# A change to a kernel

A Trainium2 kernel in raw Bass. Each change is traced through the code before it is run; then its result is given, and at the end why.

## The inputs

From the reference program:

~~~python
kernel_name = 'mk_perceiver_d1_seqx_r8_c32f46'
~~~

The reference program's inputs, by name, type and shape:

~~~text
x: float32 [128, 32, 128]
ctx_1024: float32 [128, 257, 128]
mask_Bx1x1xS2_if1: int32 [128, 1, 1, 257]
L0_xattn_Wq: float32 [128, 128]
L0_xattn_bq: float32 [128]
L0_xattn_Wk: float32 [128, 128]
L0_xattn_bk: float32 [128]
L0_xattn_Wv: float32 [128, 128]
L0_xattn_bv: float32 [128]
L0_xattn_Wo: float32 [128, 128]
L0_xattn_bo: float32 [128]
L0_attn_W_qkv: float32 [128, 384]
L0_attn_b_qkv: float32 [384]
L0_attn_W_out: float32 [128, 128]
L0_attn_b_out: float32 [128]
L0_ffn_router_w: float32 [4, 128, 4]
L0_ffn_router_b: float32 [4, 4]
L0_ffn_ln_g: float32 [4, 4, 128]
L0_ffn_ln_b: float32 [4, 4, 128]
L0_ffn_w1: float32 [4, 4, 128, 512]
L0_ffn_b1: float32 [4, 4, 512]
L0_ffn_w2: float32 [4, 4, 512, 128]
L0_ffn_b2: float32 [4, 4, 128]
~~~

## The kernel

This version passes the check below. Parts that the changes do not touch are left out, as marked.

~~~python
import struct
from contextlib import ExitStack
import concourse.bass as bass
from concourse import mybir
F32 = mybir.dt.float32
F16 = mybir.dt.float16
I32 = mybir.dt.int32
ALU = mybir.AluOpType
ACT = mybir.ActivationFunctionType
AX = mybir.AxisListType
P = 128
D = 128
H = 16
DH = D // H
G = 4
GH = H // G
GD = GH * DH
SQ = 32
# ... lines 19 to 22 left out
def wait(eng, sem, value):
    if not isinstance(value, int) or value > 0:
        eng.wait_ge(sem, value)
# ... lines 26 to 42 left out
RSTD_STEPS = 12
def inverse_deviation(dve, seed, rstd, work, tmp, var, done, base):
    newton(dve, rstd, work, tmp, done, emit_rstd(dve, seed, rstd, work, var, done, base))
    dve.wait_ge(done, base + RSTD_STEPS)
def build(nc, x, ctx, mask, Wq, bq, Wk, bk, Wv, bv, Wo, bo, W_qkv, b_qkv, W_out, b_out,
          router_w, router_b, ln_g, ln_b, w1, b1, w2, b2, out):
    B, _, _ = x.shape
    SK = ctx.shape[1]
    KM = SK - 1
    KC = KM // P
    T = B * SQ
    NT = T // P
    PB = P // SQ
# ... lines 56 to 61 left out
    with ExitStack() as whole:
        def sb(scope, name, shape, dt):
            return scope.enter_context(nc.sbuf_tensor(name, shape, dt))
        def sem(name):
            return whole.enter_context(nc.semaphore(name))
        pair = [whole.enter_context(nc.psum_tensor(f"pair{i}", [P, 1024], F32)) for i in range(4)]
        bank = [pair[i // 2][:, 512 * (i % 2):512 * (i % 2) + 512] for i in range(8)]
        xs = sb(whole, "xs", [P, NT, D], F32)
        ident = sb(whole, "ident", [P, P], F32)
        ident16 = sb(whole, "ident16", [P, P], F16)
        seed = sb(whole, "seed", [P, 2, NT], I32)
# ... lines 73 to 79 left out
        CW = 16 * (4 + 2 * GH)
        boutR = sb(whole, "boutR", [P, D], F32)
        st2 = sb(whole, "st2", [P, NT, 6], F32)
        c_w, c_st = sem("c_w"), sem("c_st")
        PARTS = 3
        NROW = PARTS * GD
        NB4 = 4 * PB
        mv2 = sb(whole, "mv2", [P, NT, 2], F32)
        rs2, rw2, rt2, nb2 = (sb(whole, f"rs2_{i}", [P, NT], F32) for i in range(4))
        xm = sb(whole, "xm", [P, 4, D], F32)
        xmT = sb(whole, "xmT", [P, 4 * P], F32)
# ... lines 91 to 97 stand in the diff
        k2_d = nc.dram_tensor("k2_parts_dram", [2, G, GD, PARTS, 4 * P], F16, kind="Internal").ap()
        v2_d = nc.dram_tensor("v2_dram", [2, NB4, SQ, D], F32, kind="Internal").ap()
        c_ln, c_xm = sem("c_ln"), sem("c_xm")
        c_xT, c_xTc, c_pq, c_pv = sem("c_xT"), sem("c_xTc"), sem("c_pq"), sem("c_pv")
        c_hi, c_lo, c_vn = sem("c_hi"), sem("c_lo"), sem("c_vn")
# ... lines 103 to 107 left out
        def blocks_first(t):
            return t.rearrange("p (b q) -> p q b", q=SQ)
# ... lines 110 to 124 left out
        def place_queries_keys(sp, m2):
            rows = DH * PARTS
# ... lines 127 to 137 left out
        KROW, SROW = NROW + 1, NROW + 2
# ... lines 139 to 221 left out
        RB, TB = pair[0], pair[1]
        WB, OB, MB = bank[4:6], bank[6], bank[7]
        OW = 2 * H * DE
        LB = OB[:, OW:OW + G * PB]
# ... lines 226 to 911 left out
        L, E, _, F = w1.shape
        FC = F // P
        LE = L * E
        SHIFT = 2
        w1p = sb(whole, "w1p", [P, LE + SHIFT, 2, F], F16)
        w2p = sb(whole, "w2p", [P, LE + SHIFT, 2, FC, D], F16)
        w1f = w1p[:, :, :, :].rearrange("p x s f -> p (x s f)").bitcast(F32).rearrange("p (x f) -> p x f", f=F)
        w2f = w2p[:, :, :, :, :].rearrange("p x s c h -> p (x s c h)").bitcast(F32).rearrange("p (x f) -> p x f", f=F)
        rwf = sb(whole, "rwf", [P, L, E], F32)
        rows = sb(whole, "rows", [P, P], F32)
# ... lines 922 to 927 stand in the diff
            qkh = [qkh[0], [sb(S, f"qkh1{k}", [P, 4 * P], F16) for k in range(2)]]
            qkl = [qkl[0], [sb(S, f"qkl1{k}", [P, 4 * P], F16) for k in range(2)]]
            vn = [vn[0], sb(S, "vn1", [P, 4, D], F32)]
            Q2 = [Q2[0], sb(S, "Q2_1", [NROW, G, GH, SQ, NB4], F16)]
            K2 = [K2[0], sb(S, "K2_1", [NROW, G, 4 * P], F16)]
            V2 = [V2[0], sb(S, "V2_1", [P, NB4, G, GD], F32)]
            dif = [sb(S, f"dif{i}", [P, PB, G, SQ], F32) for i in range(2)]
            mx2 = [sb(S, f"mx2_{i}", [P, PB, G], F32) for i in range(2)]
            sm2 = [sb(S, f"sm2_{i}", [P, PB, G], F32) for i in range(4)]
            rc2 = [sb(S, f"rc2_{i}", [P, PB, G], F32) for i in range(4)]
            pr = [sb(S, f"pr{i}", [P, PB, G, SQ], F32) for i in range(4)]
            pT = [sb(S, f"pT{i}", [P, PB * P], F32) for i in range(2)]
# ... lines 940 to 945 stand in the diff
            c_tr, c_trc, c_o, c_oc, c_on, c_oT, c_y, c_yr = (sem("c_tr"), sem("c_trc"), sem("c_o"), sem("c_oc"),
                                                             sem("c_on"), sem("c_oT"), sem("c_y"), sem("c_yr"))
            WRN = 16 * 2 * PARTS
            class Step:
                def __init__(self, it, c):
                    self.it, self.c, self.s = it, c, 2 * it + c
                def block(self, k):
                    b = Tokens4(self.it, self.c + k)
                    return b if not isinstance(b.n, int) or 0 <= b.n < NBLK else None
                def fresh(self, k):
                    b = self.block(k)
                    return b if b and not (isinstance(b.n, int) and b.n == 0) else None
# ... lines 958 to 979 left out
            with nc.Block() as block:
                @block.sync
                def _(sp):
                    sp.wait_ge(c_pool, 1)
                    sp.dma_start(rows[0:LE, :], ln_g.rearrange("l e h -> (l e) h")).then_inc(e_row, 16)
                    sp.dma_start(rows[32:32 + LE, :], ln_b.rearrange("l e h -> (l e) h")).then_inc(e_row, 16)
                    sp.dma_start(rows[64:64 + LE * FC, :], b1.rearrange("l e (c f) -> (l e c) f", f=P)).then_inc(e_row, 16)
                    sp.dma_start(rwf[:, :, :], router_w.rearrange("l h e -> h l e")).then_inc(e_small, 16)
                    sp.dma_start(rbR[:, :, :].rearrange("p l e -> p (l e)"),
                                 router_b.rearrange("(a l) e -> a (l e)", a=1).broadcast_to((P, LE))).then_inc(e_small, 16)
                    for r in (0, 32):
                        sp.dma_start(b2f[r:r + LE, :], b2.rearrange("l e h -> (l e) h")).then_inc(e_small, 16)
                    w1_rows = w1.rearrange("l e h f -> h (l e) f")
                    w2_rows = w2.rearrange("l e (c f) h -> f (l e c) h", f=P)
                    def step(st):
                        f, new = st.block(2), st.fresh(2)
                        v = st.fresh(1)
                        if v:
                            wait(sp, c_o, 4 * (v.n - 1))
                            sp.wait_ge(c_pool, 3)
                            sp.wait_ge(c_vw[v.m2], 16 * (v.d2 + 1))
                            place_values(sp, v.m2)
                        if new:
                            for k in range(2):
                                write_queries_keys(sp, f.n, f.d2, f.m2, k)
                            write_values(sp, f.n, f.m2)
                            sp.wait_ge(c_pool, 3)
                            sp.wait_ge(c_wr[f.m2], WRN * (f.d2 + 1))
                            wait(sp, c_s, 4 * f.n - 4)
                            place_queries_keys(sp, f.m2)
                        if f:
                            n = LE // NBLK
                            own = bass.ds(n * f.n + SHIFT, n)
                            sp.dma_start(w1f[:, own, :], w1_rows[:, bass.ds(n * f.n, n), :]).then_inc(e_w, 16)
                            sp.dma_start(w2f[:, own, :].rearrange("p x (c h) -> p (x c) h", c=FC),
                                         w2_rows[:, bass.ds(FC * n * f.n, FC * n), :]).then_inc(e_w, 16)
                    blocks(step)(sp)
                    sp.wait_ge(e_row, 48)
                    sp.wait_ge(e_small, 64)
                    sp.wait_ge(e_w, 16 * 2 * NBLK)
# ... lines 1020 to 1025 stand in the diff
                    def step(st):
                        f = st.block(2)
                        for w in range(4):
                            sc, nm, tr, pv, ot, y = side_by_side(st, w)
                            if f and w == 0:
                                pool.wait_ge(c_wm, 3)
                                wait(pool, c_on, GH * (4 * st.s - 1))
                                pool.wait_ge(c_xm, 4 * f.n + 4)
                                blk = bass.ds(4 * f.n, 4)
                                pool.tensor_tensor(xs[:, blk, :], xs[:, blk, :], boutR[:, :].unsqueeze(1).broadcast_to((P, 4, D)),
                                                   ALU.add).then_inc(c_bias, 1)
                            if pv is not None:
                                i, r = (w + 1) % 2, (w - 1) % 4
                                pool.wait_ge(c_rc, pv + 1)
                                pool.wait_ge(c_oc, pv + 1)
                                pool.wait_ge(c_bias, f.n + 1 if f else NBLK)
                                wait(pool, c_oT, pv - 1)
                                for h in range(GH):
                                    own = slice(SQ * h, SQ * (h + 1))
                                    pool.tensor_tensor(on2[i][own, :, :, :], of[i][own, :, :, h, :],
# ... lines 1046 to 1051 stand in the diff
                    def step(st):
# ... lines 1053 to 1058 stand in the diff
                            if f and w in (1, 2):
                                k = w - 1
                                act.wait_ge(c_pq, 2 * f.n + w)
                                wait(act, c_wr[f.m2], WRN * f.d2)
# ... lines 1063 to 1066 left out
                                act.activation(out, src, ACT.Identity, bias=bqk_c[:, k:k + 1]).then_inc(c_hi, 1)
                            if f and w == 3:
                                act.wait_ge(c_pv, f.n + 1)
                                wait(act, c_vw[f.m2], 16 * f.d2)
                                act.activation(vn[f.m2][:, :, :], bank[0][:, :].rearrange("p (t c) -> p t c", t=4),
                                               ACT.Copy).then_inc(c_vn, 1)
                            if w == 3 and st.block(3):
# ... lines 1074 to 1077 left out
                                for k in range(4):
                                    t = bass.ds(4 * b.n + k, 1)
                                    act.activation(xm[:, k, :], xs[:, t, :].rearrange("p a c -> p (a c)"), ACT.Identity,
                                                   scale=rs2[:, t], bias=nb2[:, t]).then_inc(c_xm, 1)
# ... lines 1082 to 1091 left out
                            if sc is not None:
                                i = (w + 2) % 4
                                act.wait_ge(c_dif, sc + 1)
                                wait(act, c_tr, sc - 3)
                                act.activation(pr[i][:, :, :, :], dif[w % 2][:, :, :, :], ACT.Exp).then_inc(c_exp, 1)
                    blocks(step)(act)
                @block.vector
                def _(dve):
                    def prepare():
                        dve.wait_ge(c_st, NT)
                        dve.bn_aggr(mv2[:, NT - 1, :], st2[:, NT - 1, :]).then_inc(c_ln, 1)
                        dve.wait_ge(c_ln, NT + RSTD_STEPS + 1)
# ... lines 1104 to 1113 stand in the diff
                                dve.wait_ge(c_s, sc + 1)
                                dve.tensor_reduce(mx2[i][:, :, :], sv, AX.X, ALU.max).then_inc(c_mx, 1)
                                dve.wait_ge(c_mx, sc + 1)
                                wait(dve, c_exp, sc - 1)
                                dve.tensor_tensor(dif[i][:, :, :, :], sv, mx2[i][:, :, :].unsqueeze(3).broadcast_to((P, PB, G, SQ)),
                                                  ALU.subtract).then_inc(c_dif, 1)
# ... lines 1120 to 1133 left out
                            if ot is not None:
                                dve.wait_ge(c_on, GH * (ot + 1))
                                wait(dve, c_y, ot - 1)
                                dve.transpose(out=oT2[w % 2][:, :, :].rearrange("p b q -> p (b q)"),
                                              in_=on2[w % 2][:, :, :, :].rearrange("p b g d -> p (b g d)")).then_inc(c_oT, 1)
                            if y is not None:
                                dve.wait_ge(c_y, y + 1)
                                dve.wait_ge(c_bias, (st.block(0) if w == 3 else st.block(-1)).n + 1)
                                dve.tensor_tensor(xs[:, bass.ds(y, 1), :], bank[7][:, 0:D].unsqueeze(1),
                                                  xs[:, bass.ds(y, 1), :], ALU.add).then_inc(c_yr, 1)
                                dve.wait_ge(c_yr, y + 1)
# ... lines 1145 to 1156 stand in the diff
                                if w == 2:
                                    pe.wait_ge(c_qk[m], 16 * (GH + 1) * (bl.d2 + 1))
                                wait(pe, c_dif, sc - 1)
                                t = (w + 2) % 4
                                for b in range(PB):
                                    for g in range(G):
                                        last = pe.matmul(bank[2 + w % 2][:, (b * G + g) * SQ:(b * G + g + 1) * SQ],
                                                         Q2[m][:, g, :, :, t * PB + b].rearrange("k h q -> k (h q)"),
                                                         K2[m][:, g, (t * PB + b) * SQ:(t * PB + b + 1) * SQ], start=True, stop=True)
                                last.then_inc(c_s, 1)
                            if f and w == 0:
                                wait(pe, c_vn, f.n)
                                pe.wait_ge(c_xm, 4 * f.n + 4)
                                for k in range(4):
                                    last = pe.transpose(bank[0][:, k * P:(k + 1) * P], xm[:, k, :], ident[:, :])
# ... lines 1172 to 1176 left out
                            if f and w == 3:
                                for k in range(4):
                                    last = pe.matmul(bank[0][:, k * D:(k + 1) * D], xmT[:, k * P:(k + 1) * P], Wqkv[:, 2 * D:E3],
                                                     start=True, stop=True)
                                last.then_inc(c_pv, 1)
                            if tr is not None:
                                pe.wait_ge(c_exp, tr + 1)
                                wait(pe, c_trc, tr - 1)
                                for b in range(PB):
                                    last = pe.transpose(bank[4 + w % 2][:, b * P:(b + 1) * P],
# ... lines 1187 to 1193 left out
                            if pv is not None:
                                bl = st.block((w - 1) // 4)
# ... lines 1196 to 1199 left out
                                wait(pe, c_oc, pv)
                                t = (w - 1) % 4
                                for b in range(PB):
                                    last = pe.matmul(bank[6][:, b * P:(b + 1) * P],
                                                     pT[(w + 1) % 2][:, b * P:(b + 1) * P],
# ... lines 1205 to 1328 stand in the diff
            mv4 = [sb(S, f"mv4_{i}", [P, 4, 2], F32) for i in range(2)]
            rs4 = [sb(S, f"rs4_{i}", [P, 4], F32) for i in range(2)]
            rw4 = [sb(S, f"rw4_{i}", [P, 4], F32) for i in range(2)]
            rt4, sd4 = (sb(S, f"rt4_{i}", [P, 4], F32) for i in range(2))
# ... lines 1333 to 1335 left out
            lg, lc, sL, z, th, sel, sel2, rank = (sb(S, n, [P, 4, E], F32)
# ... lines 1337 to 1339 left out
            gt, ge = (sb(S, n, [P, 4, E, E], F32) for n in ("gt", "ge"))
# ... lines 1341 to 1348 left out
            LNS = 8 + RSTD_STEPS
# ... lines 1350 to 1353 left out
            RSTEPS = 14
# ... lines 1355 to 1408 left out
            with nc.Block() as block:
                @block.sync
                def _(sp):
                    for b in range(NBLK):
                        sp.wait_ge(d_acc, ACC0 + 4 * E * (LAST + b + 1))
                        sp.dma_start(out_tiles[:, 4 * b:4 * b + 4, :], hs[:, 4 * b:4 * b + 4, :]).then_inc(o_out, 16)
                    sp.wait_ge(o_out, 16 * NBLK)
                @block.gpsimd
                def _(pool):
                    def unit(u, v, f, third, e, final):
                        if u:
                            h = FC // 2
                            pool.wait_ge(d_hi, 2 * u.n + 1)
                            wait(pool, d_y, u.n - 1)
                            pool.tensor_tensor(gl[u.m2][:, 0:h, :], gf[u.m2][:, 0:h, :], gh[u.m2][:, 0:h, :],
                                               ALU.subtract).then_inc(d_loP, 1)
                    steps(pool, unit)
                @block.scalar
                def _(act):
                    def unit(u, v, f, third, e, final):
                        if u:
                            for c in range(FC):
                                act.wait_ge(d_h, FC * u.n + c + 1)
                                if c == 0:
                                    wait(act, d_loP, u.n - 1)
                                    wait(act, d_loD, u.n - 1)
                                act.activation(gf[u.m2][:, c, :], hb[c][:, :], ACT.Gelu, scale=1.0 / WS,
                                               bias=b1c[:, u.step.expert(u.e), c]).then_inc(d_g, 1)
                                if c % 2 == 1:
                                    wait(act, d_y, u.n - 1)
                                    act.wait_ge(d_g, FC * u.n + c + 1)
                                    act.activation(gh[u.m2][:, c - 1:c + 1, :], gf[u.m2][:, c - 1:c + 1, :],
                                                   ACT.Copy).then_inc(d_hi, 1)
                        if f and e == 1:
                            act.wait_ge(d_xT, f.n + 1)
                            wait(act, d_h, FC * E * (f.n - 1))
                            act.activation(xh[f.m2][:, :], tbk[:, :], ACT.Copy).then_inc(d_xh, 1)
# ... lines 1446 to 1451 stand in the diff
                    def deviations(f):
                        base = LNS * f.n
                        mv, rs, rw = mv4[f.m2], rs4[f.m2], rw4[f.m2]
                        dve.wait_ge(d_acc, 4 * E * f.n + 4 * E)
                        for k in range(4):
                            dve.bn_stats(st4[:, k, :], hs[:, f.tile(k), :].rearrange("p a c -> p (a c)")).then_inc(d_ln, 1)
                        dve.wait_ge(d_ln, base + 4)
                        dve.memset(turn[:, :], 0.0)
                        for k in range(4):
                            dve.bn_aggr(mv[:, k, :], st4[:, k, :]).then_inc(d_ln, 1)
                        dve.wait_ge(d_ln, base + 8)
                        inverse_deviation(dve, seed, rs[:, :], rw[:, :], rt4[:, :], mv[:, :, 1], d_ln, base + 8)
                    def normalise(f, final):
                        mv, rs = mv4[f.m2], rs4[f.m2]
                        dve.wait_ge(d_ln, LNS * f.n + LNS)
                        wait(dve, d_xT, f.n)
                        for k in range(4):
                            dve.tensor_scalar(xc[:, k, :], hs[:, f.tile(k), :].rearrange("p a c -> p (a c)"),
                                              mv[:, k, 0:1], rs[:, k:k + 1], ALU.subtract, ALU.mult).then_inc(d_x, 1)
                        if final:
# ... lines 1472 to 1477 stand in the diff
                        wait(dve, d_y, u.n - 1)
                        dve.scalar_tensor_tensor(gl[u.m2][:, h:FC, :], gf[u.m2][:, h:FC, :], 1.0, gh[u.m2][:, h:FC, :],
                                                 ALU.mult, ALU.subtract).then_inc(d_loD, 1)
                    def combine(v, final):
                        dve.wait_ge(d_y, v.n + 1)
                        dve.wait_ge(d_acc, 4 * v.n + ACC0)
                        dve.wait_ge(d_comb, v.step.n + 1)
                        if final and v.e == 0:
                            due = v.step.n - LAST + 2
                            dve.wait_ge(d_sum, min(due, NBLK) if isinstance(due, int) else due)
                        for k in range(4):
                            t = hs[:, v.step.tile(k), :].rearrange("p a c -> p (a c)")
                            dve.scalar_tensor_tensor(t, yb[v.m2][:, k * D:(k + 1) * D], comb[v.step.m2][:, k, v.e:v.e + 1],
                                                     t, ALU.mult, ALU.add).then_inc(d_acc, 1)
                    def route(f):
                        base = RSTEPS * f.n
# ... lines 1494 to 1496 left out
                        own = lambda t: t[:, :, :].unsqueeze(3).broadcast_to((P, 4, E, E))
# ... lines 1498 to 1515 left out
                        dve.tensor_reduce(rank[:, :, :], gt[:, :, :, :], AX.X, ALU.add).then_inc(d_r, 1)
                        dve.wait_ge(d_r, base + 10)
                        dve.tensor_scalar(sel[:, :, :], rank[:, :, :], 1.5, None, ALU.is_lt).then_inc(d_r, 1)
                        dve.wait_ge(d_r, base + 11)
                        dve.tensor_tensor(sL[:, :, :], sel[:, :, :], lg[:, :, :], ALU.mult).then_inc(d_r, 1)
                        dve.wait_ge(d_r, base + 12)
                        dve.tensor_reduce(top[:, :], sL[:, :, :], AX.X, ALU.add).then_inc(d_r, 1)
                        dve.wait_ge(d_r, base + 13)
                        dve.scalar_tensor_tensor(z[:, :, :], wide(top[:, :]), -0.5, lg[:, :, :], ALU.mult, ALU.add).then_inc(d_r, 1)
                    def unit(u, v, f, third, e, final):
                        if f and e == 0:
# ... lines 1527 to 1539 stand in the diff
                            combine(v, final)
                        if f and e == 3:
                            dve.tensor_scalar(sel2[:, :, :], sel[:, :, :], 0.5 / WS, None, ALU.mult).then_inc(d_comb2, 1)
                            dve.wait_ge(d_comb2, f.n + 1)
                            dve.wait_ge(d_th, f.n + 1)
                            dve.scalar_tensor_tensor(comb[f.m2][:, :, :], th[:, :, :], 1.0, sel2[:, :, :],
                                                     ALU.add, ALU.mult).then_inc(d_comb, 1)
                    steps(dve, unit, low_weights, lead=True)
                @block.tensor
                def _(pe):
                    def hidden(u):
# ... lines 1551 to 1553 left out
                        for c in range(FC):
                            wait(pe, d_g, FC * (u.n - 1) + c + 1)
                            for k, part in enumerate((0, 0, 1)):
                                last = pe.matmul(hb[c][:, :], w1p[:, u.step.expert(u.e), part, c * P:(c + 1) * P].rearrange("p a f -> p (a f)"),
                                                 x[k][u.step.m2][:, :], start=(k == 0), stop=(k == 2))
                            last.then_inc(d_h, 1)
                    def outputs(v):
                        wait(pe, d_acc, 4 * v.n + (ACC0 - 4))
                        le = v.step.expert(v.e)
# ... lines 1563 to 1565 left out
                        for c in range(FC):
# ... lines 1567 to 1570 left out
                            for t in range(4):
                                for k, part in enumerate((0, 1, 0)):
                                    g = (gh, gh, gl)[k][v.m2]
                                    last = pe.matmul(yb[v.m2][:, t * D:(t + 1) * D], g[:, c, t * P:(t + 1) * P],
# ... lines 1575 to 1577 left out
                    def unit(u, v, f, third, e, final):
                        if u:
                            hidden(u)
                        if f and e == 1:
                            pe.wait_ge(d_x, 4 * f.n + 4)
                            wait(pe, d_xl, f.n)
                            for k in range(4):
                                last = pe.transpose(tbk[:, k * P:(k + 1) * P], xc[:, k, :], ident[:, :])
# ... lines 1586 to 1621 left out
~~~

## The check

Each version is built for the chip and then run in the instruction-level simulator with its race detector on. The run must end, and the outputs must be finite and agree with the reference within bounds. A version can fail by a data race, a semaphore race, a deadlock, NaN or inf, wrong values, a read of memory that it has not written, or a refusal by the build. The simulator fills memory that was never written with NaN and refuses most reads of bytes that still belong to an earlier tile. The race detector takes semaphore waits and drains, with what follows from them, as order. Queue order serves between TensorE's matmuls and transposes, except in the row-tile case below; on another engine it does not order a compute instruction's write after an earlier compute instruction's read, whatever the distance. It also counts as data races, when nothing orders them, two engines on one PSUM bank and 32-partition quadrant, reads included; two matmuls from different row tiles of one tiling mode into one bank and quadrant; and two Pool instructions in which different Q7 cores both read or both write the same 16 partitions, the cores being counted from each operand's start partition. A wait on an engine's compute instruction covers its earlier compute instructions. Most reads of SBUF or PSUM bytes last written under another tensor's name are refused, padding included.

## Change 1, to the kernel above

~~~diff
--- before.py
+++ after.py
@@ -91,7 +91,8 @@
         qkh = [[sb(whole, f"qkh0{k}", [P, 4 * P], F16) for k in range(2)]]
         qkl = [[sb(whole, f"qkl0{k}", [P, 4 * P], F16) for k in range(2)]]
         vn = [sb(whole, "vn0", [P, 4, D], F32)]
-        Q2 = [sb(whole, "Q2_0", [NROW, G, GH, SQ, NB4], F16)]
+        hs = sb(whole, "hs", [P, NT, D], F32)
+        Q2 = [hs[0:NROW, :, :].rearrange("p t c -> p (t c)").bitcast(F16).rearrange("p (g h q b) -> p g h q b", g=G, h=GH, q=SQ)]
         K2 = [sb(whole, "K2_0", [NROW, G, 4 * P], F16)]
         V2 = [sb(whole, "V2_0", [P, NB4, G, GD], F32)]
         q2_d = nc.dram_tensor("q2_parts_dram", [2, G, GD, PARTS, 4 * P], F16, kind="Internal").ap()
@@ -922,6 +923,45 @@
         b2f = sb(whole, "b2f", [P, D], F32)
         rbR = sb(whole, "rbR", [P, L, E], F32)
         e_row, e_small, e_w = sem("e_row"), sem("e_small"), sem("e_w")
+        NSTEP = L * (NT // 4)
+        WS = 64.0
+        rwp = sb(whole, "rwp", [P, 2, L, E], F16)
+        b2p = sb(whole, "b2p", [P, D], F16)
+        pick = sb(whole, "pick", [P, LE, P], F16)
+        b1c = sb(whole, "b1c", [P, LE, FC], F32)
+        srw = sb(whole, "srw", [P, L, E], F32)
+        lower = sb(whole, "lower", [P, E, E], F32)
+        gain = sb(whole, "gain", [P, LE], F32)
+        e_h1, e_h2, e_lo1, e_lo2 = sem("e_h1"), sem("e_h2"), sem("e_lo1"), sem("e_lo2")
+        def high_weights(act, le):
+            x, own = bass.ds(le, 1), bass.ds(le + SHIFT, 1)
+            wait(act, e_lo1, le - SHIFT + 1)
+            act.activation(w1p[:, x, 0, :].rearrange("p a f -> p (a f)"), w1f[:, own, :].rearrange("p a f -> p (a f)"),
+                           ACT.Copy, scale=gain[:, x]).then_inc(e_h1, 1)
+            wait(act, e_lo2, le - SHIFT + 1)
+            act.activation(w2p[:, x, 0, :, :].rearrange("p a c h -> p (a c h)"), w2f[:, own, :].rearrange("p a f -> p (a f)"),
+                           ACT.Copy, scale=WS).then_inc(e_h2, 1)
+        def low_weights(dve, le):
+            x, own = bass.ds(le, 1), bass.ds(le + SHIFT, 1)
+            dve.wait_ge(e_h1, le + 1)
+            dve.scalar_tensor_tensor(w1p[:, x, 1, :].rearrange("p a f -> p (a f)"), w1f[:, own, :].rearrange("p a f -> p (a f)"),
+                                     gain[:, x], w1p[:, x, 0, :].rearrange("p a f -> p (a f)"),
+                                     ALU.mult, ALU.subtract).then_inc(e_lo1, 1)
+            dve.wait_ge(e_h2, le + 1)
+            dve.scalar_tensor_tensor(w2p[:, x, 1, :, :].rearrange("p a c h -> p (a c h)"), w2f[:, own, :].rearrange("p a f -> p (a f)"),
+                                     WS, w2p[:, x, 0, :, :].rearrange("p a c h -> p (a c h)"),
+                                     ALU.mult, ALU.subtract).then_inc(e_lo2, 1)
+        nb3 = sb(whole, "nb3", [P, NT], F32)
+        mv3 = sb(whole, "mv3", [P, NT, 2], F32)
+        rs3, rw3, rt3 = (sb(whole, f"rs3_{i}", [P, NT], F32) for i in range(3))
+        HEAD, FIRST_HS = 24, 8
+        e_fill, e_pick = sem("e_fill"), sem("e_pick")
+        e_T, e_cols, e_gain, e_b1, e_srw = sem("e_T"), sem("e_cols"), sem("e_gain"), sem("e_b1"), sem("e_srw")
+        e_rwh, e_b2, e_ln = sem("e_rwh"), sem("e_b2"), sem("e_ln")
+        d_acc = sem("d_acc")
+        def attended(act, t):
+            act.activation(hs[:, t, :], xs[:, t, :], ACT.Identity, scale=rs3[:, t:t + 1],
+                           bias=nb3[:, t:t + 1]).then_inc(d_acc, E)
         with ExitStack() as S:
             E3 = 3 * D
             NBLK = NT // 4
@@ -940,6 +980,12 @@
             of = [sb(S, f"of{i}", [P, PB, G, GH, DH], F32) for i in range(2)]
             on2 = [sb(S, f"on2_{i}", [P, PB, G, DH], F32) for i in range(2)]
             oT2 = [sb(S, f"oT2_{i}", [P, PB, SQ], F32) for i in range(2)]
+            b2t = sb(S, "b2t", [P, D], F16)
+            ones32 = sb(S, "ones32", [P, P], F32)
+            cols = sb(S, "cols", [P, P], F32)
+            lnbd = sb(S, "lnbd", [P, LE, LE], F32)
+            b1r = sb(S, "b1r", [LE, F], F32)
+            WLOAD = 16 * 2 * NBLK
             c_pool, c_bias = sem("c_pool"), sem("c_bias")
             c_s, c_mx, c_dif, c_exp, c_sum, c_rc = (sem("c_s"), sem("c_mx"), sem("c_dif"), sem("c_exp"),
                                                            sem("c_sum"), sem("c_rc"))
@@ -1020,6 +1066,13 @@
                 @block.gpsimd
                 def _(pool):
                     pool.memset(rows[:, :], 0.0).then_inc(c_pool, 1)
+                    pool.memset(ones32[:, :], 1.0).then_inc(e_fill, 1)
+                    pool.memset(lnbd[:, :, :], 0.0).then_inc(e_fill, 1)
+                    pool.memset(b2p[:, :], 0.0).then_inc(e_fill, 1)
+                    pool.memset(lower[:, :, :], 0.0).then_inc(e_fill, 1)
+                    pool.wait_ge(e_fill, 4)
+                    for e in range(1, E):
+                        pool.memset(lower[:, e, 0:e], 1.0).then_inc(e_fill, 1)
                     pool.wait_ge(c_xm, 8)
                     pool.memset(Q2[1][:, :, :, :, :].rearrange("p g h q b -> p (g h q b)").bitcast(F32), 0.0).then_inc(c_pool, 1)
                     pool.memset(V2[1][:, :, :, :], 0.0).then_inc(c_pool, 1)
@@ -1046,6 +1099,13 @@
                                                        rc2[r][own, :, :].unsqueeze(3).broadcast_to((SQ, PB, G, DH)),
                                                        ALU.mult).then_inc(c_on, 1)
                     pool.wait_ge(c_pool, 3)
+                    pool.memset(pick[:, :, :], 0.0).then_inc(e_pick, 1)
+                    for r in (0, 32):
+                        pool.wait_ge(e_pick, 1 + r // 32)
+                        pool.affine_select(out=pick[:, :, :], in_=pick[:, :, :], compare_op=ALU.not_equal, fill=1.0,
+                                           base=-r, pattern=[[-1, LE], [0, P]], channel_multiplier=1).then_inc(e_pick, 1)
+                    pool.wait_ge(e_pick, 3)
+                    pool.wait_ge(e_fill, E + 3)
                     blocks(step)(pool)
                 @block.scalar
                 def _(act):
@@ -1053,6 +1113,24 @@
                         f = st.fresh(2)
                         for w in range(4):
                             sc, nm, tr, pv, ot, y = side_by_side(st, w)
+                            last = (st.s, w) if isinstance(st.s, int) else None
+                            if last == (0, 0):
+                                act.wait_ge(e_small, 64)
+                                act.activation(rwp[:, 0, :, :], rwf[:, :, :], ACT.Copy, scale=WS).then_inc(e_rwh, 1)
+                            if last in ((6, 3), (7, 0)):
+                                act.wait_ge(e_gain, 1)
+                                act.wait_ge(e_w, WLOAD)
+                                high_weights(act, (6, 7).index(last[0]))
+                            if last == (NBLK, 1):
+                                act.wait_ge(c_s, HEAD + 4)
+                                act.wait_ge(e_ln, HEAD + RSTD_STEPS + 1)
+                                for t in range(FIRST_HS):
+                                    attended(act, t)
+                            if last in ((NBLK, 1), (NBLK, 2)):
+                                high_weights(act, 1 + w)
+                            if last == (NBLK, 3):
+                                act.wait_ge(e_b1, LE)
+                                act.activation(b1r[:, :], bank[1][0:LE, 0:F], ACT.Copy).then_inc(e_cols, 1)
                             if f and w == 0:
                                 act.wait_ge(c_xT, f.n + 1)
                                 act.activation(xmT[:, :], bank[0][:, :], ACT.Copy).then_inc(c_xTc, 1)
@@ -1104,10 +1182,42 @@
                         late = slice(EARLY, NT)
                         inverse_deviation(dve, seed, rs2[:, late], rw2[:, late], rt2[:, late], mv2[:, late, 1], c_ln, NT + RSTD_STEPS + 1)
                         dve.scalar_tensor_tensor(nb2[:, late], mv2[:, late, 0], -1.0, rs2[:, late], ALU.mult, ALU.mult).then_inc(c_ln, 1)
+                    def constants():
+                        dve.wait_ge(e_T, 1)
+                        dve.wait_ge(e_srw, 1)
+                        dve.tensor_copy(cols[:, :], bank[7][:, D:2 * D]).then_inc(e_cols, 1)
+                        dve.tensor_copy(srw[:, :, :].rearrange("p l e -> p (l e)"), bank[7][:, 2 * D:2 * D + LE]).then_inc(e_cols, 1)
+                        dve.wait_ge(e_cols, 2)
+                        dve.tensor_scalar(gain[:, :], cols[:, 0:LE], WS, None, ALU.mult).then_inc(e_gain, 1)
+                        dve.wait_ge(e_fill, E + 3)
+                        dve.tensor_copy(lnbd[:, :, :].rearrange("p x m -> p (x m)")[:, 0:LE * LE:LE + 1], cols[:, 32:32 + LE]).then_inc(e_cols, 1)
+                        low = slice(32, 32 + LE)
+                        dve.tensor_scalar(b2p[0:LE, :], b2f[0:LE, :], WS, None, ALU.mult)
+                        dve.tensor_scalar(b2t[low, :], b2f[low, :], WS, None, ALU.mult).then_inc(e_b2, 1)
+                        dve.wait_ge(e_b2, 1)
+                        dve.scalar_tensor_tensor(b2p[low, :], b2f[low, :], WS, b2t[low, :], ALU.mult, ALU.subtract)
+                        dve.wait_ge(e_rwh, 1)
+                        dve.scalar_tensor_tensor(rwp[:, 1, :, :], rwf[:, :, :], WS, rwp[:, 0, :, :], ALU.mult, ALU.subtract)
                     def step(st):
                         f = st.fresh(2)
                         for w in range(4):
                             sc, nm, tr, pv, ot, y = side_by_side(st, w)
+                            last = (st.s, w) if isinstance(st.s, int) else None
+                            if last == (0, 0):
+                                constants()
+                            if last in ((7, 2), (7, 3)):
+                                dve.wait_ge(c_st, NT + HEAD)
+                                for t in range((w - 2) * HEAD // 2, (w - 1) * HEAD // 2):
+                                    dve.bn_aggr(mv3[:, t, :], st2[:, t, :]).then_inc(e_ln, 1)
+                            if last == (NBLK, 0):
+                                a = slice(0, HEAD)
+                                dve.wait_ge(e_ln, HEAD)
+                                inverse_deviation(dve, seed, rs3[:, a], rw3[:, a], rt3[:, a], mv3[:, a, 1], e_ln, HEAD)
+                                dve.scalar_tensor_tensor(nb3[:, a], mv3[:, a, 0], -1.0, rs3[:, a], ALU.mult, ALU.mult).then_inc(e_ln, 1)
+                            if last in ((7, 3), (NBLK, 1), (NBLK, 2), (NBLK, 3)):
+                                le = w % 4 if last[0] == NBLK else 0
+                                dve.wait_ge(e_b1, le + 1)
+                                low_weights(dve, le)
                             if sc is not None:
                                 i = w % 2
                                 sv = bank[2 + i][:, :].rearrange("p (b g k) -> p b g k", b=PB, g=G)
@@ -1145,12 +1255,26 @@
                                 dve.bn_stats(st2[:, bass.ds(y, 1), :].rearrange("p a s -> p (a s)"),
                                              xs[:, bass.ds(y, 1), :].rearrange("p a c -> p (a c)")).then_inc(c_st, 1)
                     blocks(step, prepare)(dve)
+                    dve.wait_ge(e_T, 2)
+                    dve.tensor_tensor(b1c[:, :, :].rearrange("p x c -> p c x"),
+                                      bank[0][:, 0:FC * LE].rearrange("p (c x) -> p c x", c=FC),
+                                      cols[:, 64:64 + LE * FC].rearrange("p (x c) -> p c x", c=FC), ALU.add)
                 @block.tensor
                 def _(pe):
                     def step(st):
                         f = st.fresh(2)
                         for w in range(4):
                             sc, nm, tr, pv, ot, y = side_by_side(st, w)
+                            last = (st.s, w) if isinstance(st.s, int) else None
+                            if last == (0, 0):
+                                pe.wait_ge(e_row, 48)
+                                pe.wait_ge(e_small, 64)
+                                pe.wait_ge(e_fill, 1)
+                                pe.transpose(bank[7][:, D:2 * D], rows[:, :], ident[:, :]).then_inc(e_T, 1)
+                                pe.matmul(bank[7][:, 2 * D:2 * D + LE], ones32[:, :], rwf[:, :, :].rearrange("p l e -> p (l e)"),
+                                          start=True, stop=True).then_inc(e_srw, 1)
+                            if last == (0, 3):
+                                pe.wait_ge(e_cols, 3)
                             if sc is not None:
                                 bl = st.block((w + 2) // 4)
                                 m = bl.m2
@@ -1205,124 +1329,20 @@
                                                      V2[m][:, t * PB + b, :, :].rearrange("k g c -> k (g c)"),
                                                      start=True, stop=True)
                                 last.then_inc(c_o, 1)
+                            if last in BIAS1:
+                                pe.wait_ge(e_w, WLOAD)
+                                pe.wait_ge(e_cols, 3)
+                                pe.wait_ge(c_lo, 2 * NBLK)
+                                for le in range(*BIAS1[last]):
+                                    pe.matmul(bank[1][0:LE, 0:F], lnbd[:, le, :], w1f[:, le + SHIFT, :], start=(le == 0),
+                                              stop=(le == LE - 1)).then_inc(e_b1, 1)
+                    BIAS1 = {(6, 2): (0, 1), (6, 3): (1, 2), (7, 0): (2, 3), (7, 1): (3, 4), (7, 2): (4, 6), (7, 3): (6, 8),
+                             (8, 0): (8, 10), (8, 1): (10, 12), (8, 2): (12, 14), (8, 3): (14, 16)}
                     blocks(step)(pe)
-        NSTEP = L * NBLK
-        WS = 64.0
-        moe = whole.enter_context(ExitStack())
-        hs = sb(moe, "hs", [P, NT, D], F32)
-        rwp = sb(moe, "rwp", [P, 2, L, E], F16)
-        b2p = sb(moe, "b2p", [P, D], F16)
-        pick = sb(moe, "pick", [P, LE, P], F16)
-        b1c = sb(moe, "b1c", [P, LE, FC], F32)
-        srw = sb(moe, "srw", [P, L, E], F32)
-        lower = sb(moe, "lower", [P, E, E], F32)
-        gain = sb(moe, "gain", [P, LE], F32)
-        e_h1, e_h2, e_lo1, e_lo2 = sem("e_h1"), sem("e_h2"), sem("e_lo1"), sem("e_lo2")
-        def high_weights(act, le):
-            x, own = bass.ds(le, 1), bass.ds(le + SHIFT, 1)
-            wait(act, e_lo1, le - SHIFT + 1)
-            act.activation(w1p[:, x, 0, :].rearrange("p a f -> p (a f)"), w1f[:, own, :].rearrange("p a f -> p (a f)"),
-                           ACT.Copy, scale=gain[:, x]).then_inc(e_h1, 1)
-            wait(act, e_lo2, le - SHIFT + 1)
-            act.activation(w2p[:, x, 0, :, :].rearrange("p a c h -> p (a c h)"), w2f[:, own, :].rearrange("p a f -> p (a f)"),
-                           ACT.Copy, scale=WS).then_inc(e_h2, 1)
-        def low_weights(dve, le):
-            x, own = bass.ds(le, 1), bass.ds(le + SHIFT, 1)
-            dve.wait_ge(e_h1, le + 1)
-            dve.scalar_tensor_tensor(w1p[:, x, 1, :].rearrange("p a f -> p (a f)"), w1f[:, own, :].rearrange("p a f -> p (a f)"),
-                                     gain[:, x], w1p[:, x, 0, :].rearrange("p a f -> p (a f)"),
-                                     ALU.mult, ALU.subtract).then_inc(e_lo1, 1)
-            dve.wait_ge(e_h2, le + 1)
-            dve.scalar_tensor_tensor(w2p[:, x, 1, :, :].rearrange("p a c h -> p (a c h)"), w2f[:, own, :].rearrange("p a f -> p (a f)"),
-                                     WS, w2p[:, x, 0, :, :].rearrange("p a c h -> p (a c h)"),
-                                     ALU.mult, ALU.subtract).then_inc(e_lo2, 1)
-        with ExitStack() as S:
-            b2t = sb(S, "b2t", [P, D], F16)
-            ones32 = sb(S, "ones32", [P, P], F32)
-            cols = sb(S, "cols", [P, P], F32)
-            lnbd = sb(S, "lnbd", [P, LE, P], F32)
-            b1r = sb(S, "b1r", [P, F], F32)
-            nb3 = sb(S, "nb3", [P, NT], F32)
-            mv3 = sb(S, "mv3", [P, NT, 2], F32)
-            rs3, rw3, rt3 = (sb(S, f"rs3_{i}", [P, NT], F32) for i in range(3))
-            e_fill, e_pick = sem("e_fill"), sem("e_pick")
-            e_T, e_cols, e_gain, e_b1, e_srw = sem("e_T"), sem("e_cols"), sem("e_gain"), sem("e_b1"), sem("e_srw")
-            e_rwh, e_b2, e_ln = sem("e_rwh"), sem("e_b2"), sem("e_ln")
-            d_acc = sem("d_acc")
-            with nc.Block() as block:
-                @block.gpsimd
-                def _(pool):
-                    pool.memset(ones32[:, :], 1.0).then_inc(e_fill, 1)
-                    pool.memset(lnbd[:, :, :], 0.0).then_inc(e_fill, 1)
-                    pool.memset(pick[:, :, :], 0.0).then_inc(e_fill, 1)
-                    pool.memset(b2p[:, :], 0.0).then_inc(e_fill, 1)
-                    pool.memset(lower[:, :, :], 0.0).then_inc(e_fill, 1)
-                    pool.wait_ge(e_fill, 5)
-                    for e in range(1, E):
-                        pool.memset(lower[:, e, 0:e], 1.0).then_inc(e_fill, 1)
-                    for r in (0, 32):
-                        pool.affine_select(out=pick[:, :, :], in_=pick[:, :, :], compare_op=ALU.not_equal, fill=1.0,
-                                           base=-r, pattern=[[-1, LE], [0, P]], channel_multiplier=1).then_inc(e_pick, 1)
-                        pool.wait_ge(e_pick, 1 + r // 32)
-                @block.scalar
-                def _(act):
-                    act.activation(rwp[:, 0, :, :], rwf[:, :, :], ACT.Copy, scale=WS).then_inc(e_rwh, 1)
-                    act.wait_ge(e_gain, 1)
-                    for e in range(E):
-                        high_weights(act, e)
-                    act.wait_ge(e_ln, NT + RSTD_STEPS + 1)
-                    for t in range(NT // 2):
-                        act.activation(hs[:, t, :], xs[:, t, :], ACT.Identity, scale=rs3[:, t:t + 1],
-                                       bias=nb3[:, t:t + 1]).then_inc(d_acc, E)
-                @block.vector
-                def _(dve):
-                    dve.wait_ge(e_T, 1)
-                    dve.tensor_copy(cols[:, :], bank[0][:, 0:P]).then_inc(e_cols, 1)
-                    dve.wait_ge(e_cols, 1)
-                    dve.tensor_scalar(gain[:, :], cols[:, 0:LE], WS, None, ALU.mult).then_inc(e_gain, 1)
-                    dve.wait_ge(e_fill, 2)
-                    dve.tensor_copy(lnbd[:, :, :].rearrange("p x m -> p (x m)")[:, 0:LE * P:P + 1], cols[:, 32:32 + LE]).then_inc(e_cols, 1)
-                    dve.wait_ge(c_st, 2 * NT)
-                    for t in range(NT):
-                        dve.bn_aggr(mv3[:, t, :], st2[:, t, :]).then_inc(e_ln, 1)
-                    dve.wait_ge(e_ln, NT)
-                    inverse_deviation(dve, seed, rs3[:, :], rw3[:, :], rt3[:, :], mv3[:, :, 1], e_ln, NT)
-                    dve.scalar_tensor_tensor(nb3[:, :], mv3[:, :, 0], -1.0, rs3[:, :], ALU.mult, ALU.mult).then_inc(e_ln, 1)
-                    dve.wait_ge(e_fill, E + 4)
-                    dve.wait_ge(e_rwh, 1)
-                    low = slice(32, 32 + LE)
-                    dve.tensor_scalar(b2p[0:LE, :], b2f[0:LE, :], WS, None, ALU.mult)
-                    dve.tensor_scalar(b2t[low, :], b2f[low, :], WS, None, ALU.mult).then_inc(e_b2, 1)
-                    dve.wait_ge(e_b2, 1)
-                    dve.scalar_tensor_tensor(b2p[low, :], b2f[low, :], WS, b2t[low, :], ALU.mult, ALU.subtract)
-                    dve.scalar_tensor_tensor(rwp[:, 1, :, :], rwf[:, :, :], WS, rwp[:, 0, :, :], ALU.mult, ALU.subtract)
-                    dve.wait_ge(e_srw, 1)
-                    dve.tensor_copy(srw[:, :, :].rearrange("p l e -> p (l e)"), bank[1][:, 0:LE])
-                    for e in range(E):
-                        dve.wait_ge(e_b1, e + 1)
-                        low_weights(dve, e)
-                    for t in range(NT // 2, NT):
-                        dve.tensor_scalar(hs[:, t, :], xs[:, t, :], mv3[:, t, 0:1], rs3[:, t:t + 1],
-                                          ALU.subtract, ALU.mult).then_inc(d_acc, E)
-                    dve.wait_ge(e_b1, LE)
-                    dve.tensor_copy(b1r[:, :], bank[2][:, 0:F]).then_inc(e_cols, 1)
-                    dve.wait_ge(e_T, 2)
-                    dve.tensor_tensor(b1c[:, :, :].rearrange("p x c -> p c x"),
-                                      bank[3][:, :].rearrange("p (c x) -> p c x", c=FC)[:, :, 0:LE],
-                                      cols[:, 64:64 + LE * FC].rearrange("p (x c) -> p c x", c=FC), ALU.add)
-                @block.tensor
-                def _(pe):
-                    pe.transpose(bank[0][:, 0:P], rows[:, :], ident[:, :]).then_inc(e_T, 1)
-                    pe.wait_ge(e_fill, 1)
-                    pe.matmul(bank[1][:, 0:LE], ones32[:, :], rwf[:, :, :].rearrange("p l e -> p (l e)"), start=True, stop=True
-                              ).then_inc(e_srw, 1)
-                    pe.wait_ge(e_cols, 2)
-                    for le in range(LE):
-                        pe.matmul(bank[2][:, 0:F], lnbd[:, le, :], w1f[:, le + SHIFT, :], start=(le == 0),
-                                  stop=(le == LE - 1)).then_inc(e_b1, 1)
-                    pe.wait_ge(e_cols, 3)
+                    pe.wait_ge(e_cols, 4)
+                    pe.wait_ge(c_vn, NBLK)
                     for c in range(FC):
-                        last = pe.transpose(bank[3][:, c * P:(c + 1) * P], b1r[:, c * P:(c + 1) * P], ident[:, :])
+                        last = pe.transpose(bank[0][:, c * LE:(c + 1) * LE], b1r[:, c * P:(c + 1) * P], ident[0:LE, 0:LE])
                     last.then_inc(e_T, 1)
         with ExitStack() as S:
             st4 = sb(S, "st4", [P, 4, 6], F32)
@@ -1446,6 +1466,8 @@
                         if f and e == 3:
                             act.wait_ge(d_r, RSTEPS * (f.n + 1))
                             act.activation(th[:, :, :], z[:, :, :], ACT.Tanh).then_inc(d_th, 1)
+                    for t in range(FIRST_HS, HEAD):
+                        attended(act, t)
                     steps(act, unit, high_weights)
                 @block.vector
                 def _(dve):
@@ -1472,6 +1494,17 @@
                             blk = bass.ds(4 * f.block, 4)
                             dve.wait_ge(d_x, 4 * f.n + 4)
                             dve.tensor_tensor(hs[:, blk, :], hs[:, blk, :], xs[:, blk, :], ALU.add).then_inc(d_sum, 1)
+                    def attended_late():
+                        b = slice(HEAD, NT)
+                        done = HEAD + RSTD_STEPS + 1
+                        for t in range(HEAD, NT):
+                            dve.bn_aggr(mv3[:, t, :], st2[:, t, :]).then_inc(e_ln, 1)
+                        dve.wait_ge(e_ln, done + NT - HEAD)
+                        inverse_deviation(dve, seed, rs3[:, b], rw3[:, b], rt3[:, b], mv3[:, b, 1], e_ln, done + NT - HEAD)
+                        dve.wait_ge(d_acc, E * HEAD)
+                        for t in range(HEAD, NT):
+                            dve.tensor_scalar(hs[:, t, :], xs[:, t, :], mv3[:, t, 0:1], rs3[:, t:t + 1],
+                                              ALU.subtract, ALU.mult).then_inc(d_acc, E)
                     def low_half(u):
                         h = FC // 2
                         dve.wait_ge(d_hi, 2 * u.n + 2)
@@ -1527,13 +1560,16 @@
                             if not u:
                                 deviations(f)
                             normalise(f, final)
-                        if third and e == 1:
+                        if third and e == 1 and u:
                             deviations(third)
-                        if u:
-                            low_half(u)
                         if f and e == 1:
                             dve.wait_ge(d_xh, f.n + 1)
                             dve.tensor_tensor(xl[f.m2][:, :], tbk[:, :], xh[f.m2][:, :], ALU.subtract).then_inc(d_xl, 1)
+                        if third and e == 1 and not u:
+                            deviations(third)
+                            attended_late()
+                        if u:
+                            low_half(u)
                         if f and e == 2:
                             route(f)
                         if v:
~~~

### Trace

1. Hunks in order.
- @91: `Q2[0]` becomes an F16 view of the new tensor `hs`.
- @922: constants, weight helpers, `mv3/rs3/nb3`, e_* semaphores, `d_acc` and `attended` move ahead of the attention block.
- @940: `b2t, ones32, cols, lnbd, b1r`, `WLOAD` in S.
- @1020, @1046: Pool memsets on `e_fill`; `pick` on `e_pick`.
- @1053: ACT side jobs keyed by `last = (st.s, w)`.
- @1104: DVE `constants()`, statistics and low weights, keyed the same way; `b1c` at the end.
- @1145: PE transpose/matmul into bank 7 at (0, 0), wait at (0, 3).
- @1205: PE bias matmuls into bank 1 under `if last in BIAS1`; old block removed; final transposes into bank 0.
- @1446, @1472, @1527: remaining `attended` tiles, `attended_late`, DVE reordering.

2. Sizes. `cols[:, 64:64 + LE * FC]` inside 128 columns and the step keys (7, 3), (NBLK, ..), (8, 3) fit NT=32, NBLK=8, LE=16, E=4, FC=4, F=512. `hs` is 32*128*4 = 16384 bytes per partition. `Q2[0]` is 4*4*32*16*2 = 16384 bytes on 96 rows. The view is exact, and the tensor name is the same for both uses.

3. Step numbering. In `sc`, `bl = st.block((w + 2) // 4)` and t=(w+2)%4 give sc = 4s+w+2. In `pv`, `st.block((w - 1) // 4)` and t=(w-1)%4 give pv = 4s+w-1. From the DVE `c_bias` wait, y = 4s+w-3, so y=31 falls at (8, 2). Steps 0, 6, 7 and 8 each hold a missing block or negative index, so they need Python integers for `s`. The keys can therefore be met.

4. Does `attended` at (8, 1) overwrite live queries? Tiles 0..7 are the first 4096 bytes of `Q2[0]`. Its last user is block 6, sc 24..27, and `act.wait_ge(c_s, HEAD + 4)` is 28. That closes it. `e_ln`: 24 `bn_aggr`, 12 steps to 36, `nb3` to 37; ACT waits for 24+12+1 = 37. At (7, 2), y values through 26 are done, giving c_st=59 against 56.

5. Bank 7 at (0, 0). PE waits for `e_row` 48, `e_small` 64 and `e_fill` 1, then writes columns 128..255 and 256..271. DVE waits for `e_T` 1 and `e_srw` 1, then copies. The first y matmul is y=0 at (0, 3), behind `pe.wait_ge(e_cols, 3)`, which follows both copies. No bank collision. The count 3 is cols, srw, lnbd.

6. `lnbd` diagonal: the slice 0:256:17 has 16 elements, matching `cols[:, 32:48]`. `e_fill` reaches 4+3 = 7 = E+3. `b2f` reaches DVE through PE's `e_small` wait and `e_T`. `e_pick` runs 1, 2, 3 with waits 1, 2, 3.

7. The PE bias work. The loop body begins `last = (st.s, w) if isinstance(st.s, int) else None`. The test `if last in BIAS1:` stands at the end of the body, after the `sc`, `tr`, `pv` branches. Is `last` still the tuple there? The printed `sc` branch has `last = pe.matmul(bank[2 + w % 2]...` and `last.then_inc(c_s, 1)`. The `tr` branch has `last = pe.transpose(...)`. The `pv` branch has `last = pe.matmul(bank[6]...` and, directly above the test, `last.then_inc(c_o, 1)`. It is not the tuple whenever one of these branches runs.

8. By hand:
- (6, 2): sc=28 and pv=25, so `last` is a matmul object and not a key. Range (0, 1) is not emitted.
- (6, 3): pv=26, range (1, 2) lost.
- (7, 0)..(7, 3): pv=27..30, ranges 2..8 lost.
- (8, 0): pv=31, range 8..10 lost.
- (8, 1): pv=32 is none, so the tuple can survive, unless a left-out branch for y also assigns `last`.

At most 10..16 are emitted: six increments of `e_b1`, none before (8, 1). The (0, 0) and (0, 3) tests are made before the reassignment and do work. ACT and DVE print no reassignment of `last`, so their keyed jobs run.

9. Who waits on `e_b1`? DVE at (7, 3) takes le=0 and runs `dve.wait_ge(e_b1, le + 1)`, i.e. 1, before its ordinary work of that sub-step, including the `c_oT` transpose and y=28. PE must reach (8, 1) for any increment. Its y matmul at (8, 0) is y=29, which uses the transpose ot=29 that DVE makes in (7, 3), after the blocked wait. The exact PE y lines are left out, so this cycle rests on the pipeline's data flow.

10. Independently of those lines, ACT at (8, 3) has `act.wait_ge(e_b1, LE)`, value 16, against at most 6. PE then has `pe.wait_ge(e_cols, 4)`, whose fourth increment is that ACT copy, and DVE waits for `e_T` 2. No other printed line increments `e_b1`. This hang holds on every schedule.

11. Weight aliasing, as intended: high_weights(2) overwrites slot 2 and waits for `e_lo1` 1, set by low_weights(0), itself behind `e_b1` 1. The protection is right in design; it is the wait that is never met.

12. Last block. `d_acc` gets 8*4 before and 16*4 more from ACT, 96 = E*HEAD; DVE adds 32 to reach 128. In `attended_late`, done=37, eight aggregates give 45, and the steps end at 57. The xl move makes DVE wait on `d_xh` before `low_half(u)`. ACT's same-unit work needs only `d_loD` u.n-1, so no cycle appears there.

13. Space: hs replaces Q2_0 at no cost, and the moved buffers add about 10 KiB to S. Left-out allocations prevent a total.

14. Weighing: the overwritten `last` in the PE body is certain and removes the first ten bias matmuls. DVE stops at (7, 3), and ACT's count of 16 cannot be reached either. No earlier race or bad value was found. The forecast is a deadlock on `e_b1`.

Verdict before the run: it deadlocks (chance of passing: 4 in 100).

### Result

The version deadlocked.

~~~text
DeadlockException: Deadlock detected!
simulate(): machine quiescent with 5 timeline(s) still parked — deadlock:
  Core 0: PE waits for DVE, DVE waits for PE.
  The program has branches, so an instruction said to be still to come may never run.
  Core 0: PE is stuck at I-16343 (EventSemaphore, just before kernel.py:1316): c_oT (Sem235) is 29 and must be >= 30. DVE I-15348 (StreamTranspose, kernel.py:1247) would add 1, but comes 4 instructions after I-15342, where DVE is stuck; 2 more instructions would add to it.
  Core 0: DVE is stuck at I-15342 (EventSemaphore, just before kernel.py:947): e_b1 (Sem216) is 0 and must be >= 1. PE I-16357 (Matmult, kernel.py:1337) would add 1, but comes 10 instructions after I-16343, where PE is stuck; 5 more instructions would add to it.
  Core 0: SP is stuck at I-16390 (EventSemaphore, just before kernel.py:1434): barrier_Pool_Activation_PE_DVE_SP_release (Sem97) is 0 and must be >= 1. PL I-16393 (EventSemaphore, just before kernel.py:1443) would add 4, but comes 8 instructions after I-14137, where PL is stuck; 1 more instruction would add to it.
  Core 0: ACT is stuck at I-14649 (EventSemaphore, just before kernel.py:1168): c_o (Sem232) is 31 and must be >= 32. PE I-16350 (Matmult, kernel.py:1327) would add 1, but comes 6 instructions after I-16343, where PE is stuck.
  Core 0: PL is stuck at I-14137 (EventSemaphore, just before kernel.py:1098): c_oc (Sem233) is 31 and must be >= 32. ACT I-14650 (Activation, kernel.py:1168) would add 1, but comes 1 instruction after I-14649, where ACT is stuck.
~~~

## Trying a fix

Steps 7 to 9 found this fault. The message fits: DVE holds at `e_b1` 0 for 1 (line 947), PE at `c_oT` 29 for 30, and PE has only 1 + 5 increments left, the six of step 8. `BIAS1` needs the step key recomputed before its test.

~~~diff
--- before.py
+++ after.py
@@ -1330,4 +1330,5 @@
                                                      start=True, stop=True)
                                 last.then_inc(c_o, 1)
+                            last = (st.s, w) if isinstance(st.s, int) else None
                             if last in BIAS1:
                                 pe.wait_ge(e_w, WLOAD)
~~~

All ten keys now match, so `e_b1` climbs 1 at (6, 2) to 16 at (8, 3), ahead of DVE's waits for 1 to 4 and ACT's for 16. ACT and DVE test their keys before anything printed could overwrite them. The bias group now shares steps 6 to 8 with attention, in bank 1, which block 7's projections have likely left. Code after (7, 3), the last-block statistics included, has not run yet and carries the remaining risk. Chance of passing: 77 in 100.

The patched version passed the check.

The run confirms that recomputing the key restores the bias matmuls and uncovers no second fault; the patched version was not run on a chip. The patch cures the fault and gives up no overlap or part of the change. The forecast's "Code after (7, 3)" that "has not run yet" holds for DVE only: PE was already at y=29, in (8, 0). That bank 1 was free rested on left-out lines.

## Why change 1 failed

The deciding rule, Python rebinding, comes from the code: a name tested at the end of a body holds whatever the last branch taken assigned. Before the change the bias matmuls stood in a block of their own, in an unconditional `for le in range(LE)`, with no key. A chip would hang too (not run): the Trainium skill's page on debugging hangs names unsatisfiable semaphore waits as a cause.

The trace in hindsight. The forecast was right, and by the real cause. Steps 7 and 8 decided it, and step 9 gave the very cycle reported. Step 12 is false in "ACT's same-unit work needs only `d_loD` u.n-1": the printed ACT lines also wait on `d_h`, `d_loP` and `d_y`. Step 9 rested on left-out PE y lines, and step 8 left open whether such a line reassigns `last` at (8, 1); the count of six increments settles that it does not. Step 10's ACT wait for 16 would never be met, but the run stopped earlier. Step 13 is false in "add about 10 KiB to S": the five buffers moved to S take 4352 bytes per partition, and the rest of the roughly 10 KiB is allocated in `whole`. It could form no total; the patched version shows that the space suffices. Step 1 places `b1c` in hunk @1104, but its lines stand in hunk @1145. No second fault was named, and none showed.

To carry over. When a change adds a keyed test at the end of a long loop body, follow the key's name through every branch between assignment and test, and count the instructions actually emitted for each key against the semaphore waits that need them.
